# A change to a kernel

A Trainium2 kernel in raw Bass. Each change is traced through the code before it is run; then its result is given, and at the end why.

## The inputs

The reference program's inputs, by name, type and shape:

~~~text
L0_attn_x: float32 [8, 256, 128]
L0_attn_norm_w: float32 [128]
L0_attn_in_proj_w: float32 [772, 128]
L0_attn_conv_w: float32 [256, 4]
L0_attn_conv_b: float32 [256]
L0_attn_A_log: float32 [4]
L0_attn_D: float32 [4]
L0_attn_dt_bias: float32 [4]
L0_attn_out_proj_w: float32 [128, 256]
L0_ffn_norm_gamma: float32 [128]
L0_ffn_slot_norm_gamma: float32 [128]
L0_ffn_slot_embeds: float32 [8, 64, 128]
L0_ffn_w1: float32 [8, 128, 512]
L0_ffn_b1: float32 [8, 512]
L0_ffn_w2: float32 [8, 512, 128]
L0_ffn_b2: float32 [8, 128]
L0_c: float32 [8, 128]
L0_wmod: float32 [128, 768]
~~~

## The kernel

This version passes the check below. Parts that the changes do not touch are left out, as marked.

~~~python
import concourse.bass as bass
from concourse import mybir
from contextlib import ExitStack
def kernel_body(
    nc: bass.Bass,
    x: bass.AP,
    norm_w: bass.AP,
    in_proj_w: bass.AP,
    conv_w: bass.AP,
    conv_b: bass.AP,
    A_log: bass.AP,
    D: bass.AP,
# ... lines 13 to 24 left out
):
# ... lines 26 to 28 left out
    AX = mybir.AxisListType
    B, L, DM = x.shape
    H = A_log.shape[0]
    DI = out_proj_w.shape[1]
    HD = DI // H
    TAPS = conv_w.shape[1]
    E, S, _ = slot_embeds.shape
    HID = w1.shape[2]
    P = 128
    CT = DI // P
    NT = L // P
    SL = E * S
    MT = SL // P
    HC = HID // P
    BP = 2
    TP = BP * NT
    W = BP * L
# ... lines 46 to 56 left out
    ctx = ExitStack()
    with ctx:
        def sb(name, shape, dt=fp32):
            return ctx.enter_context(nc.sbuf_tensor(name, shape, dt))
        per_pass = {}
        def sem(name, count=1):
            per_pass[name] = count
            return name, [ctx.enter_context(nc.semaphore(f"{name}_{j}")) for j in range(2)]
        def wait(eng, s, j, it, k=None):
            name, sems = s
            n = per_pass[name]
            eng.wait_ge(sems[j], it * n + (n if k is None else k))
# ... lines 69 to 79 left out
        eo = sb("eo", [P, B, MT, P + 1])
# ... lines 81 to 102 left out
        RB1, RB2 = 0, E * HC
# ... lines 104 to 106 left out
        VR = RSG + 1
        vec_nat = sb("vec_nat", [VR, P])
        vecT = sb("vecT", [P, VR])
# ... lines 110 to 114 left out
        slotsT = sb("slotsT", [P, E, B, S])
        x1tok = sb("x1tok", [P, B * NT, P])
        combT = sb("combT", [P, B, MT, L])
# ... lines 118 to 126 left out
        hh = two("hh", [P, TP, P])
        basis = two("basis", [P, TP, P])
        mods_bc = two("mods_bc", [P, BP, 5, P])
        xntok = two("xntok", [P, TP, P])
        xnT = two("xnT", [P, W])
        zsT = two("zsT", [P, CT, W])
        xcT = two("xcT", [P, CT, W])
        xhT = two("xhT", [P, CT, W])
        ut = two("ut", [P, BP, L + H])
        slots_tok = two("slots_tok", [P, W])
        xn2T = two("xn2T", [P, W])
        dv = two("dv", [P, 8, TP * H])
        Q = two("Q", [P, TP, P], bf16)
        ksm = two("ksm", [P, W], bf16)
        rsm = two("rsm", [P, H, W], bf16)
        gm = two("gm", [P, BP * GW + P])
        seg_e = two("seg_e", [P, 3, 512])
        seg_m = two("seg_m", [P, 3, 512])
        xn2tok = two("xn2tok", [P, TP, P + 1])
        rshift = two("rshift", [P, NT], bf16)
        cshift = two("cshift", [P, MT], bf16)
        rcs = two("rcs", [P, MT])
        lt_sb = [t[:, 0:NT, :] for t in seg_e]
# ... lines 150 to 156 stand in the diff
        s_pool = ctx.enter_context(nc.semaphore("s_pool"))
        s_pe0 = ctx.enter_context(nc.semaphore("s_pe0"))
        s_dve0 = ctx.enter_context(nc.semaphore("s_dve0"))
        s_act0 = ctx.enter_context(nc.semaphore("s_act0"))
        s_ut = ctx.enter_context(nc.semaphore("s_ut"))
        s_mod = ctx.enter_context(nc.semaphore("s_mod"))
        s_eo_ones = ctx.enter_context(nc.semaphore("s_eo_ones"))
        x_in = sem("x_in", 16)
        mods_in = sem("mods_in", 16 * BP)
        var_done = sem("var_done")
        root_done = sem("root_done", 2)
        h_done = sem("h_done", TP)
# ... lines 169 to 186 left out
        parts_ps = sem("parts_ps")
        ksm_done = sem("ksm_done")
        rsm_in = sem("rsm_in", 16)
# ... lines 190 to 196 stand in the diff
        y_ps = sem("y_ps", 2)
        yg_done = sem("yg_done", 2)
        o_ps = sem("o_ps", 2)
        var2_done = sem("var2_done", 2)
        var_root_done = sem("var_root_done", 2)
        h2_done = sem("h2_done", TP)
# ... lines 203 to 208 left out
        lt_done = sem("lt_done", 4)
        rshift_done = sem("rshift_done", 2)
        ls_ps = sem("ls_ps", 4)
        cshift_done = sem("cshift_done", 2)
# ... lines 213 to 215 left out
        slots_ps = sem("slots_ps", 4)
        slots_done = sem("slots_done", 2)
        slotsT_ps = sem("slotsT_ps", 2)
        slotsT_done = sem("slotsT_done", 2)
        STEPS = {"norm1": 2, "rest": 18}
        own_norm1 = sem("own_norm1", STEPS["norm1"])
# ... lines 222 to 234 stand in the diff
        eo_done = ctx.enter_context(nc.semaphore("eo_done"))
        comb_out_ps = sem("comb_out_ps", NT)
        y_out = sem("y_out", NT)
        y_sent = sem("y_sent", 16 * NT)
        rden_done = ctx.enter_context(nc.semaphore("rden_done"))
        rden = two("rden", [P, NT])
# ... lines 241 to 246 stand in the diff
        N_VEC, N_SMALL = 16 * 6, 16 * (3 + H)
        POOL_IDENT, POOL_IDENT_B, POOL_ALL = 2, 12, 16
        POOL_SE = POOL_ALL + 2
# ... lines 250 to 259 left out
        def pipeline(eng, visits, once=()):
            todo = sorted([(turns[j + 2 * it], n, j, it) for n, (turns, _) in enumerate(visits)
                           for it in range(PASSES) for j in range(2)]
# ... lines 263 to 270 left out
        def tile_cols(t, n=P):
            return slice(t * n, t * n + n)
        block = ctx.enter_context(nc.Block())
        @block.sync
        def _(sp):
            x_v = x.rearrange("b (n p) d -> p (b n) d", p=P)
            out_v = out.rearrange("b (n p) d -> p (b n) d", p=P)
            def load_x(j, it):
                sp.dma_start(xin[j][:, :, :], x_v[:, bass.ds(it * 2 * TP + j * TP, TP), :]).then_inc(x_in[1][j], 16)
# ... lines 280 to 286 left out
            sp.dma_start(dtb_row[:, :],
                         dt_bias.rearrange("(o h) -> o h", o=1).broadcast_to((P, H))).then_inc(s_small, 16)
            sp.dma_start(expA_row[:, :],
                         A_log.rearrange("(o h) -> o h", o=1).broadcast_to((P, H))).then_inc(s_small, 16)
            for h in range(H):
                sp.dma_start(d_col[(h % 2) * HD:(h % 2 + 1) * HD, h // 2:h // 2 + 1],
                             D[h:h + 1].rearrange("(o h) -> o h", o=1).broadcast_to((HD, 1))).then_inc(s_small, 16)
            sp.dma_start(se_nat[:, :, :],
                         slot_embeds.rearrange("(n a) s d -> (a s) n d", a=P // S)).then_inc(s_se, 16)
# ... lines 296 to 317 left out
            def send_parts(j, it):
                wait(sp, ksm_done, j, it)
                if j == 1 and it == 0:
                    sp.wait_ge(s_act0, ACT_RSM)
                wait_before(sp, y_ps, j, it)
                sp.dma_start(rsm[j][0:3, :, :], ksm[j][PART_ROW:PART_ROW + 3 * H, :]).then_inc(rsm_in[1][j], 16)
            pipeline(sp, [((4, 3, 2, 5), next_x), ((6, 7, 8, 9), next_mods), ((0, 1, 10, 11), send_parts)])
            def load_w1(j, it):
                sp.dma_start(w1_sb[j][:, :], w1[bass.ds(it * 2 + j, 1), :, :].rearrange("o d h -> d (o h)")
                             ).then_inc(w1_in[1][j], 16)
            def load_w2(j, it):
                sp.dma_start(w2_sb[j][:, :, :],
                             w2[bass.ds(it * 2 + j, 1), :, :].rearrange("o (c p) d -> p (o c) d", p=P)
                             ).then_inc(w2_in[1][j], 16)
# ... lines 332 to 335 left out
            wait(sp, slotsT_done, 0, PASSES - 1)
# ... lines 337 to 342 left out
            for it in range(E // 2 - 1):
                for j in range(2):
                    wait(sp, hid_ps, j, it)
                    load_w1(j, it + 1)
                sp.wait_ge(eo_ps, 2 * (it + 1))
# ... lines 348 to 392 left out
                def visit(j, it):
                    wait(pool, done, j, it, k)
                    nc.gpsimd.tensor_scalar(root[j][:, tiles], src(j)[:, tiles],
                                            (LN_EPS, RMS_EPS, NORM_FLOOR ** 2 / DM)[kind], None,
                                            ALU.max if kind == 2 else ALU.add).then_inc(pool_own[1][j], 1)
                    wait(pool, pool_own, j, it, at)
                    nc.gpsimd.tensor_tensor(root[j][:, tiles], root[j][:, tiles], neg_half[:, tiles], ALU.pow
                                            ).then_inc(ready[1][j], 1)
# ... lines 401 to 469 left out
        def _(pe):
            def mm(o, lhsT, rhs, start=True, stop=True):
                return nc.tensor.matmul(o, lhsT, rhs, start=start, stop=stop)
# ... lines 473 to 493 left out
            nc.tensor.transpose(bank[2][:, P:GB], dt_nat[:, :], ident[0:H, 0:H]).then_inc(s_pe0, 1)
# ... lines 495 to 509 left out
            def t_slot_embeds():
                pe.wait_ge(s_act0, ACT_SE_UNIT)
# ... lines 512 to 515 left out
            def t_xn(j, it):
                wait(pe, xn_done, j, it)
                wait_before(pe, comb_done, j, it)
                if j == 1 and it == 0:
                    pe.wait_ge(s_act0, ACT_WO)
# ... lines 521 to 524 left out
                def visit(j, it):
                    wait(pe, xn2_done, j, it, bi + 1)
                    for n in range(NT):
                        q = nc.tensor.transpose(bank[4 * j + bi][:, L + n * P:L + (n + 1) * P],
                                                xn2tok[j][:, bi * NT + n, 0:P], ident[:, :])
                    q.then_inc(xn2T_ps[1][j], 1)
                return visit
            def project1(j, it):
                b0, b1, b2, b3 = bank[4 * j:4 * j + 4]
                wait(pe, xnT_done, j, it)
                if it == 0:
                    pe.wait_ge(s_act0, (ACT_WIN, ACT_SN)[j])
                wait_before(pe, slotsT_done, j, it)
                mm(b2[:, :], winT[:, U0:U0 + P], xnT[j][:, :]).then_inc(proj_ps[1][j], 1)
                wait_before(pe, slots_done, j, it)
                mm(b0[:, :], winT[:, X0:X0 + P], xnT[j][:, :]).then_inc(proj_ps[1][j], 1)
                mm(b1[:, :], winT[:, X0 + P:X0 + 2 * P], xnT[j][:, :]).then_inc(proj_ps[1][j], 1)
            def scores(j, it):
# ... lines 543 to 545 left out
                for bi in range(BP):
                    o = bank[4 * j + 3 - bi]
                    mm(o[:, 0:L + H], xnT[j][:, tile_cols(bi * NT)], ut[j][:, bi, :])
                    mm(o[:, L + H:GW], xnT[j][:, tile_cols(bi * NT + 1)], ut[j][:, bi, P:L + H]).then_inc(g_ps[1][j], 1)
            def project2(j, it):
                wait(pe, g_done, j, it, 1)
                mm(bank[4 * j + 3][:, :], winT[:, Z0:Z0 + P], xnT[j][:, :]).then_inc(z_ps[1][j], 1)
            def project3(j, it):
                wait(pe, g_done, j, it, 2)
                mm(bank[4 * j + 2][:, :], winT[:, Z0 + P:Z0 + 2 * P], xnT[j][:, :]).then_inc(z_ps[1][j], 1)
            def running_sums(j, it):
# ... lines 557 to 562 left out
                mm(o4[:, :, 1, :], ones_sq[:, :], w4[:, :, 0, :], start=False).then_inc(cum_ps[1][j], 1)
# ... lines 564 to 569 left out
            def t_xh(j, it):
                for bi in range(BP):
                    wait(pe, conv_done, j, it, bi + 1)
                    wait(pe, silu_done, j, it, 4)
                    for n in range(NT):
                        for k in range(CT):
                            t = bi * NT + n
                            q = nc.tensor.transpose(bank[4 * j + bi][:, tile_cols(n * CT + k)],
                                                    xhT[j][:, k, tile_cols(t)], ident[:, :])
                    q.then_inc(xht_ps[1][j], 1)
            def segment(f):
                def visit(j, it):
# ... lines 582 to 590 left out
                    if g < 2:
                        mm(o[:, :], ksm[j][:, bi * L:bi * L + P],
                           rsm[j][:, 2 * g:2 * g + 2, bi * L:(bi + 1) * L], stop=False)
                        mm(o[:, :].rearrange("p (h t) -> p h t", h=2)[:, :, 0:P], ident_b[:, :],
                           future[:, :].unsqueeze(1).broadcast_to((P, 2, P)), start=False).then_inc(seg_ps[1][j], 1)
                    else:
                        mm(o[:, :], ksm[j][:, bi * L + P:bi * L + L],
                           rsm[j][:, :, bi * L + P:(bi + 1) * L], stop=False)
                        mm(o[:, :].rearrange("p (h t) -> p h t", h=H), ident_b[:, :],
                           future[:, :].unsqueeze(1).broadcast_to((P, H, P)), start=False).then_inc(seg_ps[1][j], 1)
# ... lines 601 to 607 stand in the diff
                        nc.tensor.matmul(bank[4 * j + bi][:, k * L:(k + 1) * L], diag_d[:, k, :],
                                         xhT[j][:, k, bi * L:(bi + 1) * L], start=k == 0, stop=False,
                                         skip_group_check=True)
                    wait(pe, m_done, j, it, 3 * bi + 3)
                    for g in range(NT):
                        for h in range(H):
                            o = bank[4 * j + bi][(h % 2) * HD:(h % 2 + 1) * HD, (h // 2) * L:(h // 2 + 1) * L]
                            if g == 0:
                                s = seg_m[j][:, h // 2, (h % 2) * L:(h % 2 + 1) * L]
                            else:
                                o, s = o[:, P:L], seg_m[j][:, 2, tile_cols(h)]
                            q = nc.tensor.matmul(o, dtx[j][:, bi * NT + g, h * HD:(h + 1) * HD], s, start=False,
                                                 stop=g == NT - 1, skip_group_check=True)
                    q.then_inc(y_ps[1][j], 1)
                return visit
            def project_out(bi):
                def visit(j, it):
                    wait(pe, yg_done, j, it, bi + 1)
                    wait(pe, basis_done, j, it)
                    for n in range(NT):
                        t = bi * NT + n
                        for k in range(CT):
                            q = mm(bank[4 * j + bi][:, tile_cols(n)], xhT[j][:, k, tile_cols(t)], wo_gated[j][:, bi, k, :],
                                   start=k == 0, stop=k == CT - 1)
                    q.then_inc(o_ps[1][j], 1)
# ... lines 633 to 638 left out
                def visit(j, it):
                    wait(pe, xn2T_done, j, it, bi + 1)
                    if bi:
                        wait(pe, comb_done, j, it, 2)
                    else:
                        wait(pe, seg_done, j, it)
                    for n in range(NT):
                        mm(by_token(j, bi, n)[:, :], xn2T[j][:, tile_cols(bi * NT + n)],
                           snT[:, :]).then_inc(lt_ps[1][j], 1)
                return visit
            def t_logits(bi):
                def visit(j, it):
                    if bi:
                        wait(pe, slotsT_done, j, it, bi)
                    else:
                        wait(pe, xn2T_done, j, it, 2)
                    wait(pe, lt_done, j, it, 2 * bi + 2)
                    for m in range(MT):
                        o = by_slot(j, bi, m // 2)
                        for n in range(NT):
                            at = (m % 2) * L + n * P
                            q = nc.tensor.matmul(o[:, at:at + P], lt_sb[j][:, n, tile_cols(m)], ident[:, :],
                                                 is_transpose=True, start=at == 0, stop=at == 512 - P,
                                                 skip_group_check=True)
                        if m % 2:
                            q.then_inc(ls_ps[1][j], 1)
                return visit
            def shifts(bi):
                def visit(j, it):
                    wait(pe, rshift_done, j, it, bi + 1)
                    wait(pe, cshift_done, j, it, bi + 1)
# ... lines 670 to 683 left out
            def fill_slots(bi):
                def visit(j, it):
                    wait(pe, disp_done, j, it, 2 * bi + 2)
                    for m in range(MT):
                        o = by_token(j, bi, m // 2)[:, (m % 2) * (P + 1):(m % 2 + 1) * (P + 1)]
                        for n in range(NT):
                            q = mm(o, e_disp[j][:, n, tile_cols(m)], xn2tok[j][:, bi * NT + n, :],
                                   start=n == 0, stop=n == NT - 1)
                        if m % 2:
                            q.then_inc(slots_ps[1][j], 1)
                return visit
            def t_slots(bi):
                def visit(j, it):
                    wait(pe, slots_done, j, it, bi + 1)
                    wait(pe, comb_done, j, it, 2 * bi + 2)
                    for m in range(MT):
                        q = nc.tensor.transpose(bank[4 * j + 2][:, tile_cols(m)], slots[j][:, m, :], ident[:, :])
                    q.then_inc(slotsT_ps[1][j], 1)
                return visit
            visits = [((2, 7, 61, 64), t_xn), ((4, 9, 65, 68), project1), ((8, 13, 69, 73), project2),
# ... lines 704 to 709 left out
                      ((41, 45, 101, 105), logits(0)), ((42, 47, 102, 106), t_xn2(1)),
                      ((43, 48, 104, 108), t_logits(0)), ((46, 50, 107, 110), shifts(0)),
                      ((49, 52, 109, 113), fill_slots(0)), ((51, 54, 111, 115), logits(1)),
# ... lines 713 to 768 stand in the diff
            for b in range(B):
                if b % 4 == 0:
                    pe.wait_ge(eo_done, E - 1 + b // 4)
# ... lines 772 to 774 left out
        def _(act):
            A = nc.scalar.activation
# ... lines 777 to 779 left out
            A(cs_t[:, :], cT[:, :], ACT.Tanh, scale=0.5).then_inc(s_act0, 1)
            act.dma_start(dt_nat[:, :], in_proj_w[DT0:ROWS, :]).then_inc(s_dt, 16)
            vecs = [
                (RB1, E * HC, b1.rearrange("e (c p) -> (e c) p", p=P)),
                (RB2, E, b2),
# ... lines 785 to 791 left out
            def rsm_rows(j):
                act.wait_ge(s_pool, POOL_ALL)
                return A(rsm[j][:, :, :], blk[:, 1, :].unsqueeze(2).broadcast_to((P, H, W)), ACT.Copy)
            rsm_rows(0)
            def slot_squares():
                act.wait_ge(s_se, 16)
                for m in range(MT):
                    A(se_sq[:, :], se_nat[:, m, :], ACT.Square, scale=float(DM) ** -0.5,
                      accum_out=se_ss[:, m:m + 1]).then_inc(s_act0, 1)
                    act.wait_ge(s_act0, ACT_SE - MT + m + 1)
            def scale_win():
# ... lines 803 to 805 left out
                A(winT[:, 0:512], bank[1][:, :], ACT.Identity, scale=w).then_inc(s_act0, 1)
                A(winT[:, U0:U0 + GB], bank[2][:, 0:GB], ACT.Identity, scale=w).then_inc(s_act0, 1)
            def unit_slots():
# ... lines 809 to 811 left out
                q.then_inc(s_act0, 1)
            def copy_wo():
                act.wait_ge(s_pe0, PE_WO)
                A(woT[:, :, :], bank[7][:, 0:CT * P].rearrange("p (k d) -> p k d", k=CT), ACT.Copy).then_inc(s_act0, 1)
            def copy_sn():
                act.wait_ge(s_dve0, DVE_G)
                act.wait_ge(s_pe0, PE_SE)
                A(snT[:, :], bank[4][:, :], ACT.Identity, scale=g_all[:, :]).then_inc(s_act0, 1)
            def small_rows():
# ... lines 821 to 824 left out
                q.then_inc(s_act0, 1)
# ... lines 826 to 833 left out
            def mean_squares1(j, it):
                squares(j, it, xntok[j], range(TP), h_done).then_inc(ms_done[1][j], 1)
            def mean_squares2(bi):
                def visit(j, it):
                    squares(j, it, xn2tok[j], range(bi * NT, (bi + 1) * NT), h2_done).then_inc(ms2_done[1][j], 1)
                return visit
            def copy_xnT(j, it):
                wait(act, xnT_ps, j, it)
                A(xnT[j][:, :], bank[4 * j + 3][:, :], ACT.Copy).then_inc(xnT_done[1][j], 1)
            def copy_xn2T(bi):
                def visit(j, it):
                    wait(act, xn2T_ps, j, it, bi + 1)
                    A(xn2T[j][:, bi * L:(bi + 1) * L], bank[4 * j + bi][:, L:2 * L], ACT.Copy
                      ).then_inc(xn2T_done[1][j], 1)
# ... lines 848 to 853 left out
            def copy_u(j, it):
                wait(act, proj_ps, j, it, 1)
                A(ut[j][:, :, 0:L], bank[4 * j + 2][:, :].rearrange("p (b t) -> p b t", b=BP), ACT.Identity,
                  scale=vecT[:, RNW:RNW + 1]).then_inc(ut_done[1][j], 1)
            def exp_dt(j, it):
                wait(act, nabs_done, j, it)
                A(dv[j][:, EDT, :], dv[j][:, NABS, :], ACT.Exp).then_inc(edt_done[1][j], 1)
            def silu_z(k):
                def visit(j, it):
                    wait(act, z_ps, j, it, k + 1)
                    A(zsT[j][:, k, :], bank[4 * j + 3 - k][:, :], ACT.Silu).then_inc(silu_done[1][j], 1)
                return visit
            def silu_x(k):
                def visit(j, it):
                    wait(act, conv_done, j, it, k + 1)
                    A(xhT[j][:, k, :], xcT[j][:, k, :], ACT.Silu).then_inc(silu_done[1][j], 1)
                return visit
            def copy_scores(j, it):
                for bi in range(BP):
                    wait(act, g_ps, j, it, bi + 1)
                    A(gm[j][:, bi * GW:(bi + 1) * GW], bank[4 * j + 3 - bi][:, 0:GW], ACT.Copy).then_inc(g_done[1][j], 1)
            def copy_parts(j, it):
                wait(act, parts_ps, j, it)
                A(ksm[j][:, :], bank[4 * j + 2][:, :].bitcast(bf16)[:, 0:W], ACT.Copy).then_inc(ksm_done[1][j], 1)
            def decay(f):
                def visit(j, it):
                    wait(act, seg_ps, j, it, f + 1)
                    if f >= 3:
                        wait(act, m_done, j, it, f - 2)
                    A(seg_e[j][:, f % 3, :], bank[4 * j + 2 + f % 2][:, :], ACT.Exp).then_inc(seg_done[1][j], 1)
                return visit
            def copy_logits(bi):
                def visit(j, it):
                    for n in range(NT):
                        wait(act, lt_ps, j, it, 2 * bi + n + 1)
                        A(lt_sb[j][:, n, :], bank[4 * j + (2, 0)[bi] + n][:, :], ACT.Copy).then_inc(lt_done[1][j], 1)
                return visit
            def exps(bi):
                def visit(j, it):
                    for n in range(NT):
                        wait(act, shift_ps, j, it, 4 * bi + n + 1)
                        A(e_disp[j][:, n, :], bank[4 * j + (2, 0)[bi] + n][:, :], ACT.Exp).then_inc(disp_done[1][j], 1)
                    for m2 in range(2):
                        wait(act, shift_ps, j, it, 4 * bi + NT + m2 + 1)
                        A(combT[:, mods(j, it, bi), 2 * m2:2 * m2 + 2, :].rearrange("p b m t -> p (b m t)"),
                          bank[4 * j + (0, 2)[bi] + m2][:, :], ACT.Exp).then_inc(comb_done[1][j], 1)
                return visit
            def copy_slotsT(bi):
                def visit(j, it):
                    wait(act, slotsT_ps, j, it, bi + 1)
                    A(slotsT[:, :, mods(j, it, bi), :].rearrange("p e b s -> p e (b s)"),
                      bank[4 * j + 2][:, :].rearrange("p (e s) -> p e s", e=E),
                      ACT.Identity, scale=vecT[:, RG:RG + 1]).then_inc(slotsT_done[1][j], 1)
                return visit
            visits = [((0, 6, 53, 56), mean_squares1), ((3, 12, 61, 65), copy_xnT), ((7.8, 14.8, 63.8, 68.8), exp_dt),
# ... lines 909 to 913 left out
                      ((41, 42, 95, 98), mean_squares2(0)), ((43, 47, 96, 101), mean_squares2(1)),
                      ((44, 48, 97, 102), copy_xn2T(0)), ((45, 49, 99, 103), copy_logits(0)),
# ... lines 916 to 932 stand in the diff
            V = nc.vector
            n0 = [0]
            def step0(q):
                n0[0] += 1
                q.then_inc(s_dve0, 1)
                dve.wait_ge(s_dve0, n0[0])
            dve.wait_ge(s_pe0, PE_C)
            step0(V.tensor_copy(cT[:, :], bank[0][:, P:P + B]))
            assert n0[0] == DVE_C
            dve.wait_ge(s_act0, ACT_TANH)
            step0(V.scalar_tensor_tensor(cs[:, :], cs_t[:, :], 1.0, cT[:, :], ALU.add, ALU.mult))
            step0(V.tensor_scalar(cs[:, :], cs[:, :], 0.5, None, ALU.mult))
            assert n0[0] == DVE_CS
            done = [{own_norm1[0]: 0, own_rest[0]: 0} for _ in range(2)]
            def step(j, it, q, own=own_rest):
                name, sems = own
                done[j][name] = done[j][name] % per_pass[name] + 1
                q.then_inc(sems[j], 1)
                wait(dve, own, j, it, done[j][name])
            def x1_tile(j, it, t, n=1):
                return x1tok[:, bass.ds(it * 2 * TP + (j * TP + t), n), :]
# ... lines 954 to 968 left out
                def visit(j, it):
                    statistics_of(j, it, 1, range(bi * NT, (bi + 1) * NT), own_rest, var2_done)
                    wait(dve, var2_done, j, it, bi + 1)
                    wait(dve, mods_in, j, it)
                    centre(j, it, 1, [bi], own_rest)
# ... lines 974 to 1021 left out
                def visit(j, it):
                    wait(dve, var_root_done, j, it, bi + 1)
                    modulation(j, it, 1, [bi], h2_done)
                return visit
            def unit1(j, it):
                wait(dve, root_done, j, it, 2)
                V.tensor_tensor(xntok[j][:, :, :], hh[j][:, :, :], root[j][:, :].unsqueeze(2).broadcast_to((P, TP, P)),
                                ALU.mult).then_inc(xn_done[1][j], 1)
            def unit2(bi):
                def visit(j, it):
                    wait(dve, ms_root_done, j, it, bi + 1)
                    V.tensor_tensor(xn2tok[j][:, of_batch(bi), 0:P], hh[j][:, of_batch(bi), :],
                                    root[j][:, of_batch(bi)].unsqueeze(2).broadcast_to((P, NT, P)), ALU.mult
                                    ).then_inc(xn2_done[1][j], 1)
# ... lines 1036 to 1047 left out
            def softplus_steps(j, it):
# ... lines 1049 to 1051 left out
                V.reciprocal(d[:, U, :], d[:, U, :]).then_inc(rec_done[1][j], 1)
# ... lines 1053 to 1084 left out
            def parts(j, it):
# ... lines 1086 to 1088 left out
                cum = bank[4 * j + 2][:, 0:TP * H].rearrange("p (t h) -> p t h", h=H)
                r = dv[j][:, PP, :].rearrange("p (t h) -> p t h", h=H)
                def part(i):
                    return Q[j][:, :, PART_ROW + i * H:PART_ROW + (i + 1) * H]
                step(j, it, V.tensor_copy(part(0), cum))
                step(j, it, V.tensor_tensor(r, cum, part(0), ALU.subtract))
                step(j, it, V.tensor_copy(part(1), r))
# ... lines 1096 to 1108 stand in the diff
                    wait(dve, g_done, j, it, bi + 1)
                    wait(dve, seg_done, j, it, f + 1)
                    if f >= 3:
                        wait(dve, y_ps, j, it, 1)
                    if g < 2:
                        n, s = 2, gm[j][:, bi * GW:bi * GW + L]
                    else:
                        n, s = H, gm[j][:, bi * GW + L + H:(bi + 1) * GW - H]
                    w = 512 // n
                    V.tensor_tensor(seg_m[j][:, g, :].rearrange("p (h t) -> p h t", h=n),
                                    seg_e[j][:, g, :].rearrange("p (h t) -> p h t", h=n),
                                    s.unsqueeze(1).broadcast_to((P, n, w)), ALU.mult).then_inc(m_done[1][j], 1)
                return visit
            def gate(bi):
                def visit(j, it):
                    wait(dve, y_ps, j, it, bi + 1)
                    v = (slice(None), slice(None), slice(bi * L, (bi + 1) * L))
                    V.tensor_tensor(xhT[j][v], bank[4 * j + bi][:, :].rearrange("p (k t) -> p k t", k=CT), zsT[j][v],
                                    ALU.mult).then_inc(yg_done[1][j], 1)
                return visit
            def x1(bi):
                def visit(j, it):
                    wait(dve, basis_done, j, it, 1)
                    wait(dve, o_ps, j, it, bi + 1)
                    step(j, it, V.tensor_tensor(x1_tile(j, it, bi * NT, NT),
                                                bank[4 * j + bi][:, 0:L].rearrange("p (t d) -> p t d", t=NT),
                                                basis[j][:, of_batch(bi), :], ALU.add))
# ... lines 1136 to 1167 stand in the diff
                      ((15, 16, 75, 77), parts), ((17, 21, 76, 81), dt_times_x), ((18, 24, 78, 84), weigh(0)),
                      ((19, 25, 79, 85), weigh(1)), ((20, 26, 80, 86), weigh(2)), ((22, 31, 82, 91), gate(0)),
                      ((23, 32, 83, 92), weigh(3)), ((27, 33, 87, 94), weigh(4)), ((28, 35, 88, 95), weigh(5)),
# ... lines 1171 to 1177 left out
            pipeline(dve, visits, once=[(3, vectors), (7, rows_of_mods)])
            dve.wait_ge(s_rows_bc, 48)
            for it in range(E // 2):
# ... lines 1181 to 1187 stand in the diff
            for it in range(B // 2):
                for j in range(2):
# ... lines 1190 to 1196 stand in the diff
                                               x1tok[:, t, :], ALU.mult, ALU.add).then_inc(y_out[1][j], 1)
_INS = ["L0_attn_x", "L0_attn_norm_w", "L0_attn_in_proj_w", "L0_attn_conv_w", "L0_attn_conv_b", "L0_attn_A_log",
        "L0_attn_D", "L0_attn_dt_bias", "L0_attn_out_proj_w", "L0_ffn_norm_gamma", "L0_ffn_slot_norm_gamma",
# ... lines 1200 to 1216 left out
~~~

## The check

Each version is built for the chip and then run in the instruction-level simulator with its race detector on. The run must end, and the outputs must be finite and agree with the reference within bounds. A version can fail by a data race, a semaphore race, a deadlock, NaN or inf, wrong values, a read of memory that it has not written, or a refusal by the build. The simulator fills memory that was never written with NaN and refuses most reads of bytes that still belong to an earlier tile.

## Change 1, to the kernel above

~~~diff
--- before.py
+++ after.py
@@ -150,7 +150,8 @@
         e_disp = [t[:, 0:NT, :] for t in seg_m]
         dtx = [t[:, :, :].rearrange("p k t -> p (k t)").rearrange("p (t c) -> p t c", t=TP) for t in xcT]
         slots = [t[:, :].rearrange("p (m d) -> p m d", m=MT) for t in slots_tok]
-        bank = [ctx.enter_context(nc.psum_tensor(f"bank{i}", [P, 512], fp32)) for i in range(8)]
+        banks = ctx.enter_context(nc.psum_tensor("banks", [P, 8, 512], fp32))
+        bank = [banks[:, i, :] for i in range(8)]
         s_c, s_vec, s_wmod, s_wmod_b, s_w, s_dt, s_wo, s_se, s_small = [
             ctx.enter_context(nc.semaphore(n))
             for n in ("s_c", "s_vec", "s_wmod", "s_wmod_b", "s_w", "s_dt", "s_wo", "s_se", "s_small")]
@@ -190,7 +191,7 @@
         g_ps = sem("g_ps", 2)
         g_done = sem("g_done", 2)
         xht_ps = sem("xht_ps", 2)
-        dtx_done = sem("dtx_done", 2)
+        dtx_done = sem("dtx_done")
         seg_ps = sem("seg_ps", 6)
         seg_done = sem("seg_done", 6)
         m_done = sem("m_done", 6)
@@ -222,13 +223,15 @@
         own_rest = sem("own_rest", STEPS["rest"])
         w1_sb = two("w1_sb", [P, HID])
         w2_sb = two("w2_sb", [P, HC, P])
-        act_h = [zsT[0], zsT[1]], [xcT[0], xcT[1]]
+        act_h = [zsT[0], xcT[0]], [zsT[1], xcT[1]]
         gate_bc = seg_e[0][:, 0:2, :].rearrange("p a (b d) -> p (a b) d", d=P)
         b2_bc = seg_e[0][:, 2, :].rearrange("p (m d) -> p m d", d=P)
         w1_in = sem("w1_in", 16)
         w2_in = sem("w2_in", 16)
         hid_ps = sem("hid_ps", HC)
         gelu_done = sem("gelu_done", HC)
+        early_hid = ctx.enter_context(nc.semaphore("early_hid"))
+        early_gelu = ctx.enter_context(nc.semaphore("early_gelu"))
         s_rows_bc = ctx.enter_context(nc.semaphore("s_rows_bc"))
         eo_sum = ctx.enter_context(nc.semaphore("eo_sum"))
         eo_ps = ctx.enter_context(nc.semaphore("eo_ps"))
@@ -241,6 +244,7 @@
         mod_dram = nc.dram_tensor("mod_dram", (B, 6 * P), fp32, kind="Internal").ap()
         PASSES = B // (2 * BP)
         EARLY = B - BP
+        HID_BANKS, OUT_BANKS, COMB_BANKS = (0, 1, 6, 7), (2, 4), (0, 1, 6, 7)
         VV, NABS, EDT, U, U2, PP, DTH, WD = range(8)
         U4 = NABS
         POOL_VAR1, POOL_MS1, POOL_DT, POOL_BASIS, POOL_VAR, POOL_MS = 1, 2, 2, 13, 14, 16
@@ -601,7 +605,7 @@
                 return visit
             def y_of(bi):
                 def visit(j, it):
-                    wait(pe, dtx_done, j, it, bi + 1)
+                    wait(pe, dtx_done, j, it)
                     if it == 0:
                         pe.wait_ge(s_act0, ACT_SMALL)
                     for k in range(CT):
@@ -713,56 +717,84 @@
                       ((53, 56, 112, 116), t_slots(0)), ((55, 58, 114, 118), t_logits(1)),
                       ((57, 60, 117, 120), shifts(1)), ((59, 63, 119, 121), fill_slots(1)),
                       ((62, 67, 122, 123), t_slots(1))]
-            def early_hidden():
-                wait(pe, slotsT_done, 0, PASSES - 1)
-                wait(pe, slotsT_done, 1, 0)
-                wait(pe, w1_in, 0, 0)
+            def first_hidden(e):
+                def visit():
+                    if e == 0:
+                        wait(pe, slotsT_done, 0, PASSES - 1)
+                        wait(pe, slotsT_done, 1, 0)
+                    wait(pe, w1_in, e, 0)
+                    for k in range(HC):
+                        n = e * HC + k
+                        if n >= 2:
+                            pe.wait_ge(early_gelu, n - 1)
+                        nc.tensor.matmul(bank[n % 2][:, 0:EARLY * S], w1_sb[e][:, tile_cols(k)],
+                                         slotsT[:, e, 0:EARLY, :].rearrange("p b s -> p (b s)"),
+                                         start=True, stop=True, skip_group_check=True).then_inc(early_hid, 1)
+                return visit
+            def expert_out(o, k, b, at):
+                for j in range(2):
+                    q = nc.tensor.matmul(o[j * S:(j + 1) * S, tile_cols(at)],
+                                         act_h[j][k // 2][:, k % 2, b * S:(b + 1) * S], w2_sb[j][:, k, :],
+                                         start=k == 0 and at == 0, stop=k == HC - 1, skip_group_check=True)
+                return q
+            def first_outputs():
+                for j in range(2):
+                    wait(pe, w2_in, j, 0)
                 for k in range(HC):
-                    nc.tensor.matmul(bank[k][:, 0:EARLY * S], w1_sb[0][:, tile_cols(k)],
-                                     slotsT[:, 0, 0:EARLY, :].rearrange("p b s -> p (b s)"),
-                                     start=True, stop=False, skip_group_check=True)
+                    pe.wait_ge(early_gelu, HC + k + 1)
+                    for b in range(EARLY):
+                        expert_out(bank[2 + b // 4], k, b, b % 4)
             pipeline(pe, visits, once=[(0, lambda: first_mods(1)), (1, mod_products), (3, t_wo), (5, t_slot_embeds),
-                                       (124, early_hidden)])
+                                       (124, first_hidden(0)),
+                                       (125, first_hidden(1)), (126, first_outputs)])
             for j in range(2):
                 wait(pe, slotsT_done, j, PASSES - 1)
+            def last_hidden():
+                pe.wait_ge(early_gelu, 2 * HC)
+                for j in range(2):
+                    for k in range(HC):
+                        nc.tensor.matmul(bank[j][:, tile_cols(k)], w1_sb[j][:, tile_cols(k)],
+                                         slotsT[:, j, EARLY:, :].rearrange("p b s -> p (b s)"),
+                                         start=k == 0, stop=k == HC - 1, skip_group_check=True).then_inc(hid_ps[1][j], 1)
+            def last_outputs():
+                for k in range(HC):
+                    for j in range(2):
+                        wait(pe, gelu_done, j, 0, k + 1)
+                    for b in range(EARLY, B):
+                        q = expert_out(bank[3], k, b, b % 4)
+                q.then_inc(eo_ps, 2)
             def hidden(it):
                 for j in range(2):
                     wait(pe, w1_in, j, it)
-                    b0 = EARLY if it == 0 and j == 0 else 0
                     for k in range(HC):
                         if j == 0:
                             wait_before(pe, gelu_done, 1, it)
                         else:
                             wait(pe, gelu_done, 0, it, k + 1)
-                        nc.tensor.matmul(bank[k][:, b0 * S:], w1_sb[j][:, tile_cols(k)],
-                                         slotsT[:, it * 2 + j, b0:, :].rearrange("p b s -> p (b s)"),
-                                         start=b0 == 0, stop=True, skip_group_check=True).then_inc(hid_ps[1][j], 1)
+                        mm(bank[HID_BANKS[k]][:, :], w1_sb[j][:, tile_cols(k)],
+                           slotsT[:, it * 2 + j, :, :].rearrange("p b s -> p (b s)")).then_inc(hid_ps[1][j], 1)
             def outputs(it):
                 if it >= 2:
                     pe.wait_ge(eo_done, 2 * (it - 1))
                 for g in range(2):
-                    o = bank[4 + 2 * (it % 2) + g]
                     for k in range(HC):
                         if g == 0:
                             for j in range(2):
                                 wait(pe, w2_in, j, it)
                                 wait(pe, gelu_done, j, it, k + 1)
                         for b in range(4):
-                            for j in range(2):
-                                at = (4 * g + b) * S
-                                q = nc.tensor.matmul(o[j * S:(j + 1) * S, tile_cols(b)],
-                                                     act_h[j][k // 2][:, k % 2, at:at + S], w2_sb[j][:, k, :],
-                                                     start=k == 0 and b == 0, stop=k == HC - 1,
-                                                     skip_group_check=True)
+                            q = expert_out(bank[OUT_BANKS[it % 2] + g], k, 4 * g + b, b)
                     q.then_inc(eo_ps, 1)
-            for it in range(E // 2):
+            last_hidden()
+            last_outputs()
+            for it in range(1, E // 2):
                 hidden(it)
                 outputs(it)
             def combine(b):
                 j, it = b % 2, b // 2
                 for n in range(NT):
                     for m in range(MT):
-                        q = mm(bank[2 * j + n][:, 0:P + 1], combT[:, b, m, tile_cols(n)], eo[:, b, m, :],
+                        q = mm(bank[COMB_BANKS[2 * j + n]][:, 0:P + 1], combT[:, b, m, tile_cols(n)], eo[:, b, m, :],
                                start=m == 0, stop=m == MT - 1)
                     q.then_inc(comb_out_ps[1][j], 1)
             pe.wait_ge(s_eo_ones, 1)
@@ -916,17 +948,37 @@
                       ((46, 50, 100, 104), copy_xn2T(1)), ((51, 52, 105, 106), exps(0)),
                       ((54, 57, 107, 109), copy_logits(1)), ((55, 58, 108, 110), copy_slotsT(0)),
                       ((59, 60, 111, 112), exps(1)), ((62, 67, 113, 114), copy_slotsT(1))]
+            def b1_of(e, k):
+                return vecT[:, RB1 + e * HC + k:RB1 + e * HC + k + 1]
+            def first_gelus(e):
+                def visit():
+                    if e:
+                        wait(act, y_ps, 1, PASSES - 1)
+                        wait(act, yg_done, 1, PASSES - 1)
+                    for k in range(HC):
+                        n = e * HC + k
+                        act.wait_ge(early_hid, n + 1)
+                        A(act_h[e][k // 2][:, k % 2, 0:EARLY * S], bank[n % 2][:, 0:EARLY * S], ACT.Gelu,
+                          bias=b1_of(e, k)).then_inc(early_gelu, 1)
+                return visit
             pipeline(act, visits, once=[(1, scale_win), (2, slot_squares), (4, unit_slots), (5, small_rows),
-                                        (10, copy_wo), (11, copy_sn), (13, lambda: rsm_rows(1).then_inc(s_act0, 1))])
+                                        (10, copy_wo), (11, copy_sn), (13, lambda: rsm_rows(1).then_inc(s_act0, 1)),
+                                        (115, first_gelus(0)), (116, first_gelus(1))])
             def gelus(it):
                 for j in range(2):
                     for k in range(HC):
                         wait(act, hid_ps, j, it, k + 1)
-                        if it:
-                            act.wait_ge(eo_ps, 2 * it)
-                        A(act_h[j][k // 2][:, k % 2, :], bank[k][:, :], ACT.Gelu,
-                          bias=vecT[:, bass.ds(it * 2 * HC + (RB1 + j * HC + k), 1)]).then_inc(gelu_done[1][j], 1)
-            for it in range(E // 2):
+                        act.wait_ge(eo_ps, 2 * it)
+                        A(act_h[j][k // 2][:, k % 2, :], bank[HID_BANKS[k]][:, :], ACT.Gelu,
+                          bias=b1_of(it * 2 + j, k)).then_inc(gelu_done[1][j], 1)
+            def last_gelus():
+                for j in range(2):
+                    for k in range(HC):
+                        wait(act, hid_ps, j, 0)
+                        A(act_h[j][k // 2][:, k % 2, EARLY * S:], bank[j][:, tile_cols(k)], ACT.Gelu,
+                          bias=b1_of(j, k)).then_inc(gelu_done[1][j], 1)
+            last_gelus()
+            for it in range(1, E // 2):
                 gelus(it)
         @block.vector
         def _(dve):
@@ -1096,13 +1148,11 @@
                 step(j, it, V.tensor_tensor(r, r, part(1), ALU.subtract))
                 V.tensor_copy(part(2), r).then_inc(parts_done[1][j], 1)
             def dt_times_x(j, it):
-                for bi in range(BP):
-                    wait(dve, xht_ps, j, it, bi + 1)
-                    V.tensor_tensor(
-                        dtx[j][:, bi * NT:(bi + 1) * NT, :].rearrange("p t (h d) -> p (t h) d", h=H),
-                        bank[4 * j + bi][:, :].rearrange("p (g d) -> p g d", d=HD),
-                        dv[j][:, DTH, bi * NT * H:(bi + 1) * NT * H].unsqueeze(2).broadcast_to((P, NT * H, HD)),
-                        ALU.mult).then_inc(dtx_done[1][j], 1)
+                wait(dve, xht_ps, j, it)
+                V.tensor_tensor(
+                    dtx[j][:, :, :].rearrange("p t (h d) -> p (t h) d", h=H),
+                    banks[:, 4 * j:4 * j + 2, :].rearrange("p b (g d) -> p (b g) d", d=HD),
+                    dv[j][:, DTH, :].unsqueeze(2).broadcast_to((P, TP * H, HD)), ALU.mult).then_inc(dtx_done[1][j], 1)
             def weigh(f):
                 def visit(j, it):
                     bi, g = divmod(f, 3)
@@ -1136,32 +1186,28 @@
                 return visit
             def token_max(bi):
                 def visit(j, it):
-                    for n in range(NT):
-                        wait(dve, lt_done, j, it, 2 * bi + n + 1)
-                        with nc.allow_low_precision("the shift of a softmax"):
-                            q = V.reduce_max(rshift[j][:, n:n + 1], lt_sb[j][:, n, :], AX.X)
-                    q.then_inc(rshift_done[1][j], 1)
+                    wait(dve, lt_done, j, it, 2 * bi + 2)
+                    with nc.allow_low_precision("the shift of a softmax"):
+                        V.reduce_max(rshift[j][:, :], lt_sb[j][:, :, :], AX.X).then_inc(rshift_done[1][j], 1)
                 return visit
             def slot_max(bi):
                 def visit(j, it):
-                    for m2 in range(2):
-                        wait(dve, ls_ps, j, it, 2 * bi + m2 + 1)
-                        with nc.allow_low_precision("the shift of a softmax"):
-                            q = V.reduce_max(cshift[j][:, 2 * m2:2 * m2 + 2],
-                                             bank[4 * j + (0, 2)[bi] + m2][:, :].rearrange("p (m t) -> p m t", m=2), AX.X)
-                    q.then_inc(cshift_done[1][j], 1)
+                    n0 = 4 * j + (0, 2)[bi]
+                    wait(dve, ls_ps, j, it, 2 * bi + 2)
+                    with nc.allow_low_precision("the shift of a softmax"):
+                        V.reduce_max(cshift[j][:, :].rearrange("p (n m) -> p n m", n=2),
+                                     banks[:, n0:n0 + 2, :].rearrange("p n (m t) -> p n m t", m=2), AX.X
+                                     ).then_inc(cshift_done[1][j], 1)
                 return visit
             def norm_slots(bi):
                 def visit(j, it):
-                    ps = [bank[4 * j + (2, 0)[bi] + m2][:, 0:2 * (P + 1)].rearrange("p (m d) -> p m d", m=2) for m2 in range(2)]
-                    for m2 in range(2):
-                        wait(dve, slots_ps, j, it, 2 * bi + m2 + 1)
-                        q = V.reciprocal(rcs[j][:, 2 * m2:2 * m2 + 2], ps[m2][:, :, P])
-                    step(j, it, q)
-                    for m2 in range(2):
-                        q = V.tensor_tensor(slots[j][:, 2 * m2:2 * m2 + 2, :], ps[m2][:, :, 0:P],
-                                            rcs[j][:, 2 * m2:2 * m2 + 2].unsqueeze(2).broadcast_to((P, 2, P)), ALU.mult)
-                    q.then_inc(slots_done[1][j], 1)
+                    n0 = 4 * j + (2, 0)[bi]
+                    ps = banks[:, n0:n0 + 2, 0:2 * (P + 1)].rearrange("p n (m d) -> p n m d", m=2)
+                    wait(dve, slots_ps, j, it, 2 * bi + 2)
+                    step(j, it, V.reciprocal(rcs[j][:, :].rearrange("p (n m) -> p n m", n=2), ps[:, :, :, P]))
+                    V.tensor_tensor(slots[j][:, :, :].rearrange("p (n m) d -> p n m d", n=2), ps[:, :, :, 0:P],
+                                    rcs[j][:, :].rearrange("p (n m) -> p n m", n=2).unsqueeze(3).broadcast_to((P, 2, 2, P)),
+                                    ALU.mult).then_inc(slots_done[1][j], 1)
                 return visit
             visits = [((0, 4, 52, 57), statistics1), ((1, 6.5, 54, 59), centre1), ((2, 8, 58, 61), modulate1),
                       ((6, 11, 66, 68), unit1), ((10, 13, 71, 73), dt_in), ((12, 14, 72, 74), conv_and_softplus),
@@ -1181,7 +1227,7 @@
                 for g in range(2):
                     dve.wait_ge(eo_ps, 2 * it + g + 1)
                     o = eo[:, 4 * g:4 * g + 4, it, 0:P]
-                    V.tensor_tensor(o, bank[4 + 2 * (it % 2) + g][:, :].rearrange("p (b d) -> p b d", d=P),
+                    V.tensor_tensor(o, bank[OUT_BANKS[it % 2] + g][:, :].rearrange("p (b d) -> p b d", d=P),
                                     b2_bc[:, it, :].unsqueeze(1).broadcast_to((P, 4, P)), ALU.add).then_inc(eo_sum, 1)
                     dve.wait_ge(eo_sum, 2 * it + g + 1)
                     V.tensor_tensor(o, o, gate_bc[:, 4 * g:4 * g + 4, :], ALU.mult).then_inc(eo_done, 1)
@@ -1190,7 +1236,7 @@
                     for n in range(NT):
                         t = (it * 2 + j) * NT + n
                         wait(dve, comb_out_ps, j, it, n + 1)
-                        ps = bank[2 * j + n]
+                        ps = bank[COMB_BANKS[2 * j + n]]
                         V.reciprocal(rden[j][:, n:n + 1], ps[:, P:P + 1]).then_inc(rden_done, 1)
                         dve.wait_ge(rden_done, t + 1)
                         V.scalar_tensor_tensor(x1tok[:, t, :], ps[:, 0:P], rden[j][:, n:n + 1],
~~~

### Trace

1. The hunks in order.
- The eight PSUM tensors become one tensor `banks`, with `bank[i]` as its slices.
- `dtx_done` counts 1 per pass.
- `act_h[0]` = zsT[0], xcT[0]; `act_h[1]` = zsT[1], xcT[1]. New semaphores `early_hid`, `early_gelu`.
- `HID_BANKS` (0,1,6,7), `OUT_BANKS` (2,4), `COMB_BANKS` (0,1,6,7).
- `y_of` waits for the whole `dtx_done`.
- PE: `first_hidden(0/1)` into banks 0/1 at turns 124, 125; `first_outputs` into banks 2/3 at 126; then `last_hidden`, `last_outputs`, and `hidden`/`outputs` from it=1; `combine` remapped.
- ACT: `first_gelus` at turns 115, 116, then `last_gelus`, `gelus` from it=1.
- DVE: `dt_times_x`, `token_max`, `slot_max`, `norm_slots` merged; the expert and combine reads remapped.

2. Sizes. Four turns per visit give PASSES=2; with BP=2, B=8 and EARLY=6. `project1` fills 512 columns with W, so L=256, NT=2, TP=4. `snT` copies 512 columns, so SL=512, MT=4. `j*S:(j+1)*S` over two j, and B·S=512, give S=64, E=8. `act_h[j][k//2][:, k%2]` gives HC=4, CT=2. EARLY·S=384.

3. Merged DVE operands.
- `dt_times_x`: `banks[:, 4j:4j+2, :]` grouped `(b g)` has b step 512 and g covering 512 contiguous columns, so the grouping is uniform. With H=4, HD=64 this gives 16 groups, equal to TP·H. The partition row of `banks` is 4096 elements, so the later steps stay inside it. One PSUM input. `wait(dve, xht_ps, j, it)` asks for it·2+2, both batches. One increment per pass matches the count of 1, and `y_of` waits it+1.
- `norm_slots`: `ps[:, :, :, 0:P]` is partition plus three dims, the broadcast `rcs` likewise; one `step` as before, so `STEPS["rest"]` stays 18.
- `slot_max` and `token_max` wait 2·bi+2, the later of the two old waits. `slot_max` output is `(n m)`, index 2·m2+m as before.
These close.

4. Are banks 0–3 free for the early work? `first_hidden(0)` waits `slotsT_done` j=0 at pass 1 in full (value 4). `copy_slotsT(1)` follows `t_slots(1)`, which waits `slots_done` 2 and `comb_done` 4, covering the readers of banks 0/1 (`norm_slots(1)`) and 2/3 (`exps(1)`); bank 2's last reader is `copy_slotsT` itself. slotsT batches 0..5 are j=0 pass 0 (0,1), j=1 pass 0 (2,3) and j=0 pass 1 (4,5), if `mods` follows the `x1_tile` order; `mods` is left out. Both waits are present.

5. Bank rotation n=0..7. n=0→bank 0, n=1→bank 1, n=2 waits `early_gelu`≥1 (GELU 0 read bank 0), n=7 waits ≥6 (GELU 5 read bank 1). ACT waits `early_hid`≥n+1. Each semaphore has one incrementing engine. PE turns 124–126 come after 123, ACT turns 115/116 after 114, and ACT's turn 114 needs only PE's turn 123, so no cycle forms. SP's later w1 loads, `load_w1(j, it + 1)`, come after `wait(sp, slotsT_done, 0, PASSES - 1)`; the w1 and w2 loads for it=0 sit in left-out lines.

6. Who last used `act_h[0]`? zsT[0] is read by `gate` on DVE and xcT[0] (as `dtx`) by `y_of` on PE, pass 1, j=0. `early_hid`≥1 follows `slotsT_done` j=0, which descends from `yg_done` through `project_out`, `x1`, the second norm and the logits. `gate` waits `y_ps`. For e=1 the waits on `y_ps` and `yg_done` of j=1 are explicit. Closed.

7. `first_outputs` flags. For k=0, b=0 starts bank 2 (at=0) for both j, on partitions 0–63 and 64–127, separate quadrants. b=1..3 find cleared bits and overwrite; b=4 starts bank 3; b=5 overwrites. The Trainium skill, page "PSUM — Partial Sum Buffer", allows this idiom for disjoint columns. `early_gelu`≥HC+k+1 covers GELU k of both experts. In `last_outputs`, b=6,7 give at=2,3 with `start` false; bank 3's bits on columns 256–511 were cleared by b=4 and no matmul has touched bank 3 there since, so k=0 overwrites. `eo_ps` rises by 2 at once: DVE waits 1 then 2, ACT waits 2·it, SP 2·(it+1). Values 2,4,6,8 are all reached, but DVE's wait for 1 names a value skipped by the jump 0→2; a single increment meets it, so it is not ambiguous.

8. `last_hidden`. `early_gelu`≥8 frees banks 0/1. Output `bank[j][:, tile_cols(k)]`, 128 columns, matches (B−EARLY)·S=128. `start=k == 0` clears the bank's bits, later k overwrite fresh columns. `last_gelus` waits `hid_ps` j in full (4), so ACT never reads bank j while PE writes it; j=1 writes bank 1 while ACT reads bank 0. ACT writes columns 384–511 of `act_h`; `first_outputs` reads 0–383, disjoint. SP's `wait(sp, hid_ps, j, 0)` reaches 4 after all readers of w1_sb[j], since the page "TensorE: Matmul & The Clock Gate" states matmuls finish in program order.

9. `hidden(1)`. j=0 waits `wait_before(pe, gelu_done, 1, 1)`, which by its use means pass 0 complete (4): banks 0/1 are read. Banks 6/7 were last read by j=1, pass 1; PE waited `slotsT_done` j=1 in full, which descends from `comb_done` 4 and `slots_done`. j=1 waits `gelu_done` j=0 at 4+k+1 per bank. `gelus(1)` waits `eo_ps`≥2 before overwriting `act_h`.

10. `outputs`. it=1 writes banks 4,5. Their last reader is `norm_slots(1)` of j=1 (n0=4), ordered by `slots_done` before `t_slots(1)`. it=2 writes banks 2,3 after `eo_done`≥2, which follows DVE's reads at it=0. it=3 writes banks 4,5 after `eo_done`≥4. DVE reads bank 2 of it=2 while PE writes bank 3: distinct banks.

11. `combine`. b=0 waits `eo_done`≥7, b=4 waits ≥8. Old: banks 0–3, apart from output banks 4–7. New: 0,1,6,7, apart from 2–5, so DVE's pending read of bank 5 meets no write. Banks 0,1,6,7 were last read by `gelus(3)`, which `outputs(3)` waited for. The j→bank map stays one to one; the reuse wait between combines lies in left-out lines.

12. Aliases. `gate_bc` and `b2_bc` live in seg_e[0], untouched by the change. `b1_of(e,k)` equals the old index RB1+(2it+j)·HC+k. The early GELUs' bias `vecT` was written long before.

13. ACT neighbours. `first_gelus` follows `copy_slotsT(1)` with no shared bytes. PE reads `slotsT[:, e, 0:EARLY]` while ACT may write batch 7, disjoint, as `early_hidden` ordering also showed by its two waits. GELU n+2 reads the rewritten bank after the `early_hid` wait. The removed `early_hidden` waits all reappear in `first_hidden`.

14. Weighing. No certain fault follows from the printed lines. The riskiest new accesses are the start-less group in `last_outputs`, closed by b=4's `start` in `first_outputs`, and the early write to zsT[1]/xcT[1], closed by `wait(act, yg_done, 1, PASSES - 1)`. Residual risk lies in the two-bank PSUM reads, the increment by 2 and the left-out w2 loads. The version is expected to pass.

Verdict before the run: it passes the check (chance of passing: 72 in 100).

### Result

The version passed the check.

## Why change 1 passed

A near version failed with a data race:

~~~text
PsumBankConflict: PSUM bank conflict (core 0): Activation READ(banks) and the earlier PE WRITE(banks) both use PSUM bank 0, partitions 0-31, and nothing orders them: the earlier instruction is PE instruction #640 and engine Activation is only synchronized with PE instructions through #637.
Prior Instruction I-1300 :  PE Matmult out=[dt.float32@banks_set+384:[[4096, 128], [1, 128]]] in=[dt.float32@slotsT_set+384:[[4096, 128], [1, 128]], dt.float32@w1_sb0_set+384:[[512, 128], [1, 128]]] start_tensor_calc=False stop_tensor_calc=True tile_size=(128, 128) tile_position=(0, 0)  update:S[hid_ps_0]++1
[cut]
~~~

From that version to this one:

~~~diff
--- before.py
+++ after.py
@@ -224,5 +224,5 @@
         w1_sb = two("w1_sb", [P, HID])
         w2_sb = two("w2_sb", [P, HC, P])
-        act_h = [zsT[0], zsT[1]], [xcT[0], xcT[1]]
+        act_h = [zsT[0], xcT[0]], [zsT[1], xcT[1]]
         gate_bc = seg_e[0][:, 0:2, :].rearrange("p a (b d) -> p (a b) d", d=P)
         b2_bc = seg_e[0][:, 2, :].rearrange("p (m d) -> p m d", d=P)
@@ -975,5 +975,5 @@
                 for j in range(2):
                     for k in range(HC):
-                        wait(act, hid_ps, j, 0, k + 1)
+                        wait(act, hid_ps, j, 0)
                         A(act_h[j][k // 2][:, k % 2, EARLY * S:], bank[j][:, tile_cols(k)], ACT.Gelu,
                           bias=b1_of(j, k)).then_inc(gelu_done[1][j], 1)
~~~

The weakest place is `last_hidden`. It packs four outputs into one bank, `bank[j][:, tile_cols(k)]` for k = 0..3, 128 columns each, and raises `hid_ps` after every matmul. The Trainium skill, page "PSUM — Partial Sum Buffer", states the deciding rule: two engines on the same bank and quadrant collide even on disjoint columns, so guards go by bank, not by address. `last_gelus` obeys it with `wait(act, hid_ps, j, 0)`, which asks for the full count of 4, so no GELU reads bank j until its last matmul has finished.

The near version had `wait(act, hid_ps, j, 0, k + 1)`. The other line that differs, `act_h`, changes only which tiles the GELUs write and the expert matmuls read, not how reads of bank 0 are ordered, so the message does not bear on it. The first GELU of that version's `last_gelus` could read columns 0–127 of bank 0 after one increment while k = 1..3 were still being written. The message matches: PE #640 writes `banks_set+384` (k = 3), reads `w1_sb0_set+384`, has `start_tensor_calc=False` and updates `hid_ps_0`; Activation is synchronized only through #637, three earlier, the k = 0 matmul. The reader is likely the k = 0 GELU of j = 0. Message and page agree.

The per-k wait still stands in `gelus`, where it is safe because each k has its own bank, `HID_BANKS[k]`; the original kernel likewise used `bank[k]`.

The trace in hindsight. Step 8 decided it: it saw that `last_gelus` waits `hid_ps` in full (4), so ACT does not read bank j while PE writes it. Steps 4 (`mods`), 5 (the w1 and w2 loads for it=0), 9 (`wait_before`) and 11 (the reuse wait between combines) rested on left-out lines; step 2 inferred its sizes, of which the message's offset 384 and width 128 agree with EARLY·S and (B−EARLY)·S. The pass settles, for the build and simulator only, the two-bank PSUM reads, the `eo_ps` increment by 2 and the start-less group in `last_outputs`; behaviour on the chip is not run. The trace named no fault.

To carry over. When a change packs several matmul outputs that had a bank each into column ranges of one PSUM bank, check that the reader's wait covers the last matmul into that bank, not only the one whose columns it reads, or that the later matmuls wait for the reader.
